# A change to a kernel

A Trainium2 kernel in raw Bass. Each change is traced through the code before it is run; then its result is given, and at the end why.

## The inputs

The reference program's inputs, by name, type and shape:

~~~text
L0_attn_x: float32 [4, 2048, 512]
L0_attn_mu_r: float32 [512]
L0_attn_mu_k: float32 [512]
L0_attn_mu_v: float32 [512]
L0_attn_wkv_w: float32 [512]
L0_attn_wkv_u: float32 [512]
L0_attn_Wr: float32 [512, 512]
L0_attn_Wk: float32 [512, 512]
L0_attn_Wv: float32 [512, 512]
L0_attn_Wo: float32 [512, 512]
L0_ffn_W1: float32 [2048, 512]
L0_ffn_W2: float32 [512, 2048]
L0_ffn_W3: float32 [2048, 512]
~~~

## The kernel

This version passes the check below. Parts that the changes do not touch are left out, as marked.

~~~python
from contextlib import ExitStack
import concourse.bass as bass
import numpy as np
from concourse import mybir
B, T, C, H = 4, 2048, 512, 2048
P = 128
N = 512
PAIRS = B * T // (2 * N)
PAIRS_PER_ROW = T // (2 * N)
KT = C // P
TT = N // P
FT = H // P
EPS = 1e-5
START = -1e38
R_UNITS = 6 * KT
# ... lines 16 to 23 left out
DOWN_A = [("wo", 0)]
# ... lines 25 to 32 left out
DOWN_B = [("w2", j) for j in range(FT)] + [("wo", c) for c in range(KT)]
ND = len(DOWN_A)
STEP_OF = {i: j for at in (SPREAD_AT, EXTRA_AT) for j, i in at.items()} | {ND - 2: FT, ND - 1: FT}
def down_splits(j):
    return [i for i in range(ND) if (i if i < 2 else STEP_OF[i - 2] + 1) == j]
# ... lines 38 to 51 left out
            order += [("w1", j + 1), ("w3", j + 1)]
    return order
SPLITS = first_splits()
SPLIT_AT = {u: n for n, u in enumerate(SPLITS)}
RAWS = first_raws()
RAW_AT = {u: n for n, u in enumerate(RAWS)}
RAW = 4
def freed_by(raw):
# ... lines 60 to 65 stand in the diff
    def dram(name, shape):
        return nc.dram_tensor(name, shape, f32, kind="Internal").ap()
    r_split = dram("r_split", [12, P, 2 * C])
    u_split = dram("u_split", [4 * FT, P, 2 * C])
    d_split = dram("d_split", [ND, P, 2 * C])
    spilled = dram("spilled", [ND, P, N])
    token_rows = dram("token_rows", [2, 2, N])
    half_turned = dram("half_turned", [FT * P, C])
    turned = dram("turned", [FT, P, C])
    ctx = ExitStack()
    with ctx:
        def sb(name, shape, dt=f32, stack=ctx):
            return stack.enter_context(nc.sbuf_tensor(name, shape, dt))
        def sem(name):
            return ctx.enter_context(nc.semaphore(name))
        gamma = [ctx.enter_context(nc.psum_tensor(f"gamma{i}", [P, N], f32)) for i in range(3)]
        alpha = ctx.enter_context(nc.psum_tensor("alpha", [P, N], f32))
        acc = [ctx.enter_context(nc.psum_tensor(f"acc{i}", [P, C], f32)) for i in range(TT)]
        r_bank = [gamma[0], alpha, gamma[2], gamma[1]]
        wring = [sb(f"wring{i}", [P, 2, C], f32r) for i in range(3)]
        wlast = sb("wlast", [P, 2, C // 2], f32r)
        vring = [sb(f"vring{i}", [P, 2, C], f32r) for i in range(2)]
        hid = [sb(f"hid{i}", [P, 2, N], f32r) for i in range(SLOTS)]
# ... lines 89 to 98 left out
        xs_high = sb("xs_high", [P, 7, 2, N], f32r)
        xs_low = sb("xs_low", [P, 7, 2, N], f32r)
        kvr = [None, sb("kvr1", [P, 3, KT, N])]
        with ExitStack() as early:
            x0 = sb("x0", [P, 2 * TT, C], f32, early)
        kvr[0] = sb("kvr0", [P, 3, KT, N])
        with ExitStack() as early:
            had = sb("had", [P, 2, P], f32, early)
# ... lines 107 to 113 stand in the diff
        attf = sb("attf", [P, N])
        pab = sb("pab", [P, 3, N + 1])
        res = sb("res", [P, TT, C])
        xrow = sb("xrow", [P, 2, C])
        tok = sb("tok", [P, 2, N])
        vec = sb("vec", [P, 5, KT])
        one_less_mu = sb("one_less_mu", [P, 3, KT])
        decay = sb("decay", [P, KT])
        exp_w = sb("exp_w", [P, KT])
        keep = sb("keep", [P, PAIRS + 1])
        keep3 = sb("keep3", [P, 3 * (2 * PAIRS + 1)])
        reset3 = sb("reset3", [P, 3 * (2 * PAIRS + 1)])
        half = sb("half", [P, TT])
        carry = sb("carry", [P, KT, 3])
        carry_kept = sb("carry_kept", [P, 3])
        stats = sb("stats", [P, 2 * TT, 6])
        mean_var = sb("mean_var", [P, 2 * TT, 2])
        var_eps = sb("var_eps", [P, TT])
        mean_rstd = sb("mean_rstd", [P, 2, 2, TT])
# ... lines 133 to 137 left out
        def counted(name, n):
            s = sem(name)
            per[s.name] = n
            return s
        vec_loaded, had_loaded = sem("vec_loaded"), sem("had_loaded")
        x0_loaded = [sem(f"x0_loaded{i}") for i in range(4)]
        xt0_loaded = [sem(f"xt0_loaded{i}") for i in range(2)]
        raw_loaded = [sem(f"raw_loaded{i}") for i in range(RAW)]
        w2_loaded = [sem(f"w2_loaded{i}") for i in range(W2_LOADS)]
        turned_loaded = [sem(f"turned_loaded{i}") for i in range(W2_LOADS)]
        half_stored, turned_stored = sem("half_stored"), sem("turned_stored")
        w_stored = [sem(f"w_stored{i}") for i in range(3)]
        last_stored = sem("last_stored")
        v_stored = [sem(f"v_stored{i}") for i in range(2)]
# ... lines 152 to 158 stand in the diff
        xt_loaded = counted("xt_loaded", 64)
        tok_stored = counted("tok_stored", 32)
        tok_loaded = counted("tok_loaded", 32)
        res_loaded = counted("res_loaded", 32)
        out_stored = counted("out_stored", 32)
        w2_psum = sem("w2_psum")
        r_done = counted("r_done", R_UNITS)
        r_bank_done = counted("r_bank_done", 18)
        u_done = counted("u_done", 7 * FT)
        da_done, db_done = counted("da_done", ND), counted("db_done", ND)
        acc_a_tile, acc_b_tile = counted("acc_a_tile", TT - 1), counted("acc_b_tile", TT - 1)
        w2_copied = sem("w2_copied")
        split_hi = sem("split_hi")
        decay_made = sem("decay_made")
        mix_prev, mix_hi = counted("mix_prev", R_UNITS), counted("mix_hi", R_UNITS)
        kvr_ready = counted("kvr_ready", R_UNITS)
# ... lines 175 to 177 left out
        ha_hi, hb_hi = counted("ha_hi", ND), counted("hb_hi", ND)
        wkv_exp = counted("wkv_exp", 32)
        split_lo = sem("split_lo")
        sum_made = sem("sum_made")
        rstd_ready = counted("rstd_ready", 2)
        const_made = sem("const_made")
        pro_step = sem("pro_step")
        mix_full, mix_lo = counted("mix_full", R_UNITS), counted("mix_lo", R_UNITS)
# ... lines 186 to 189 left out
        ha_lo, hb_lo = counted("ha_lo", ND), counted("hb_lo", ND)
# ... lines 191 to 193 left out
        out_ready = counted("out_ready", 2 * TT)
# ... lines 195 to 198 left out
        def wait(eng, s, t, k):
            value = t * per[s.name] + k
            if not isinstance(value, int) or value > 0:
                eng.wait_ge(s, value)
        block = ctx.enter_context(nc.Block())
        def over_pairs(eng, pair):
            pair(0)
            with eng.Fori(1, PAIRS - 1) as s:
                pair(s)
            pair(PAIRS - 1)
        def is_last(s):
            return isinstance(s, int) and s == PAIRS - 1
        def is_first(s):
            return isinstance(s, int) and s == 0
        def down_unit(unit):
            return unit[1] if unit[0] == "w2" else FT + unit[1]
        def split_place(unit):
            if unit[0] == "r":
                return wring[unit[1] % 3][:, :, :]
            if unit[0] == "d":
                return vring[unit[1] % 2][:, :, :]
            return wlast[:, :, :] if unit[2] == 3 else wring[unit[2]][:, :, :]
        def split_source(unit):
            if unit[0] != "u":
                return raw[RAW_AT[unit] % RAW][:, :]
            if unit[2] == 0:
                return raw[RAW_AT["w1", unit[1]] % RAW][:, :]
            if unit[2] == 3:
                return raw[RAW_AT["w3", unit[1]] % RAW][:, C // 2:]
# ... lines 228 to 248 left out
        def _(sp):
# ... lines 250 to 259 left out
            def d_from(unit):
                return d_split[down_unit(unit)].rearrange("p (a c) -> p a c", a=2)
            def load_r(r, n):
                if isinstance(r, int) and r <= 1:
                    s, k = stored_in(("r", n % 12))
                    sp.wait_ge(s, k)
                if n < 3:
                    if isinstance(r, int) and r == 1:
                        s, k = stored_in(("u", FT - 1, n))
                        sp.wait_ge(s, k)
                    wait(sp, u_done, r - 1, 7 * (FT - 1) + 2 * n + 2)
                else:
                    wait(sp, r_done, r, n - 2)
                sp.dma_start(wring[n % 3][:, :, :].bitcast(f32), r_from(n)).then_inc(w_loaded[n % 3], 16)
            def load_u(s, j, i):
                if isinstance(s, int) and s == 1:
                    e, k = stored_in(("u", j, i))
                    sp.wait_ge(e, k)
                if i == 3:
                    if j:
                        wait(sp, u_done, s, 7 * j)
                    else:
                        wait(sp, u_done, s - 1, 7 * FT)
                    sp.dma_start(wlast[:, :, :].bitcast(f32), u_from(j, i)).then_inc(last_loaded, 16)
                    return
                if j:
                    wait(sp, u_done, s, 7 * (j - 1) + 2 * i + 2)
                else:
                    wait(sp, r_done, s, R_UNITS - 2 + i)
                sp.dma_start(wring[i][:, :, :].bitcast(f32), u_from(j, i)).then_inc(w_loaded[i], 16)
            def load_down_a(s, i):
                if i < 2:
                    wait(sp, db_done, s - 1, ND - 1 + i)
                else:
                    wait(sp, da_done, s, i - 1)
                if isinstance(s, int) and s == 1:
                    e, k = stored_in(("d", i))
                    sp.wait_ge(e, k)
                sp.dma_start(vring[i % 2][:, :, :].bitcast(f32), d_from(DOWN_A[i])).then_inc(v_loaded[i % 2], 16)
            def load_down_b(s, i):
                if is_first(s):
                    e, k = stored_in(("d", DOWN_A.index(DOWN_B[i])))
                    sp.wait_ge(e, k)
                    e, k = stored_in(("d", ND - 2 + i % 2))
                    sp.wait_ge(e, k)
                if i < 2:
                    wait(sp, da_done, s, ND - 1 + i)
# ... lines 307 to 312 stand in the diff
            def store_att_b(s, c):
# ... lines 314 to 324 stand in the diff
                else:
                    wait(sp, stats_made, r - 1, 8)
                sp.dma_start(xrow[:, :, :], quarter(r, q)).then_inc(x_loaded, 16)
            def load_columns(r, kt):
                if kt == 0:
                    wait(sp, shift_ready, r, 1)
                sp.dma_start(xt[:, kt, 1:2 * N + 1], x_t[bass.ds(r * P, P), kt * 2 * N:(kt + 1) * 2 * N])\
                    .then_inc(xt_loaded, 16)
# ... lines 333 to 342 left out
            def load_residual(s, h):
                if h:
                    wait(sp, out_stored, s, 16)
                else:
                    wait(sp, out_stored, s - 1, 32)
                sp.dma_start(res[:, :, :], rows(x, s, h)).then_inc(res_loaded, 16)
            def store_out(s, h):
                wait(sp, out_ready, s, TT * (h + 1))
                sp.dma_start(rows(out, s, h), res[:, :, :]).then_inc(out_stored, 16)
            def first_half(s, j):
                if j == 0 and not is_last(s):
                    load_rows(s + 1, 0)
                if j == 1 and not is_first(s):
                    store_out(s - 1, 1)
                if not is_last(s):
# ... lines 358 to 365 left out
                if j == 7:
                    load_residual(s, 0)
                if j in (11, 14):
                    store_att_b(s, (j - 11) // 3)
            def next_units(s, j, i):
                if j + 1 < FT:
                    load_u(s, j + 1, i)
                elif not is_last(s):
                    if i < 3:
# ... lines 375 to 384 stand in the diff
                next_units(s, j, 1)
                if j:
                    store_hidden_b(s, j - 1)
# ... lines 388 to 423 stand in the diff
                    source = w_units["kvr"[name[1] // KT]][name[1] % KT]
                elif name[0] == "d":
                    kind, i = DOWN_A[name[1]]
                    source = turned[i] if kind == "w2" else w_units["wo"][i]
                    if kind == "w2":
                        sp.wait_ge(turned_stored, 16 * W2_LOADS)
                else:
                    source = w_units[name[0]][name[1]]
                if m >= RAW:
                    sp.wait_ge(split_lo, freed_by(RAWS[m - RAW]) + 1)
                sp.dma_start(raw[m % RAW][:, :], source).then_inc(raw_loaded[m % RAW], 16)
            raws = [0]
            def store_split(unit):
                n = SPLIT_AT[unit]
                sp.wait_ge(split_lo, n + 1)
                to = r_from(unit[1]) if unit[0] == "r" else d_from(DOWN_A[unit[1]]) if unit[0] == "d" \
# ... lines 440 to 444 left out
            def first_up_step(j):
# ... lines 446 to 449 left out
                if j:
                    store_hidden_b(0, j - 1)
# ... lines 452 to 483 left out
            def first_down_step(n):
# ... lines 485 to 495 left out
                if 12 <= n + 3 < R_UNITS:
                    load_r(0, n + 3)
                if n + 3 >= R_UNITS:
                    store_split(("u", 0, n + 3 - R_UNITS))
# ... lines 500 to 518 left out
            for n in range(R_UNITS):
                first_down_step(n)
            def pair(s):
                for j in range(FT):
                    if is_first(s):
                        first_up_step(j)
                    else:
                        up_step(s, j)
                if is_first(s):
                    for i in down_splits(FT):
                        store_split(("d", i))
                    load_u(1, 0, 3)
# ... lines 531 to 538 stand in the diff
                wait(pool, var_ready, r, h + 1)
                wait(pool, tok_stored, r - 1, 16 * (h + 1))
                pool.tensor_tensor(mean_rstd[:, h, 1, :], var_eps[:, :], half[:, :], ALU.pow).then_inc(rstd_ready, 1)
            def lo(unit):
                pool.wait_ge(split_hi, SPLIT_AT[unit] + 1)
                to = split_place(unit)
                pool.tensor_tensor(to[:, 1, :], split_source(unit), to[:, 0, :].bitcast(f32), ALU.subtract)\
                    .then_inc(split_lo, 1)
            def make_sums(j):
                w1, w3 = (raw[RAW_AT[name, j] % RAW] for name in ("w1", "w3"))
# ... lines 549 to 583 left out
            with pool.Fori(2, PAIRS) as r:
# ... lines 585 to 587 left out
        def _(pe):
            def wait_split(unit):
                pe.wait_ge(split_lo, SPLIT_AT[unit] + 1)
            def up_weights(s, j, i):
                if is_first(s):
                    wait_split(("u", j, i))
                elif i == 3:
                    pe.wait_ge(last_loaded, 16 * ((s - 1) * FT + j + 1))
                else:
                    pe.wait_ge(w_loaded[i], 16 * ((s - 1) * 24 + 12 + j + 1))
                return wlast if i == 3 else wring[i]
            def r_weights(r, n):
                if isinstance(r, int) and r == 0:
                    if n < 12:
                        wait_split(("r", n))
                    else:
                        pe.wait_ge(w_loaded[n % 3], 16 * ((n - 12) // 3 + 1))
                else:
                    pe.wait_ge(w_loaded[n % 3], 16 * ((r - 1) * 24 + 4 + n // 3 + 1))
                return wring[n % 3]
            def down_a_weights(s, i):
                if is_first(s):
                    wait_split(("d", i))
                else:
# ... lines 612 to 617 stand in the diff
                i, half_unit = LEFT_AT[piece]
                bank = alpha if piece == 2 else gamma[(j + 2) % 3] if piece in (5, 3) else gamma[j % 3]
                fresh = piece in (1, 2, 5)
                w = up_weights(s, j, i)
                if piece == 1:
                    if j == 0:
                        wait(pe, xs_hi, s, 7)
                        wait(pe, xs_lo, s, 7)
                        wait(pe, kvr_ready, s, R_UNITS - 3)
                    elif j == 1:
                        wait(pe, kvr_ready, s, R_UNITS)
                    else:
                        wait(pe, gate_b_sum, s, j - 1)
                elif piece == 2:
                    if j == 0:
                        wait(pe, kvr_ready, s, R_UNITS - 2)
                    else:
                        wait(pe, gate_a_sum, s, j)
                elif piece == 5:
                    if j == 0:
                        wait(pe, kvr_ready, s, R_UNITS - 1)
# ... lines 639 to 651 left out
                last.then_inc(u_done, 1)
            def down_tile(w, a, tt, first, final):
                col = slice(tt * P, (tt + 1) * P)
                pe.matmul(acc[tt][:, :], a[:, 0, col], w[:, 0, :], start=first, stop=False)
                pe.matmul(acc[tt][:, :], a[:, 1, col], w[:, 0, :], start=False, stop=False)
                return pe.matmul(acc[tt][:, :], a[:, 0, col], w[:, 1, :], start=False, stop=final)
            def down_a(s, i, tiles):
# ... lines 659 to 662 left out
                for tt in tiles:
                    if i == 0:
                        wait(pe, out_ready, s - 1, TT + tt + 1)
                    last = down_tile(w, hid[i % SLOTS], tt, i == 0, i == ND - 1)
                    if tt == TT - 1:
                        last.then_inc(da_done, 1)
                    elif i == ND - 1:
                        last.then_inc(acc_a_tile, 1)
            def down_b(s, i):
                wait(pe, hb_hi, s, i + 1)
                wait(pe, hb_lo, s, i + 1)
                w = down_b_weights(s, i)
                for tt in range(TT):
                    if i == 0:
                        wait(pe, out_ready, s, tt + 1)
                    last = down_tile(w, hid[(i + ND) % SLOTS], tt, i == 0, i == ND - 1)
                    if tt == TT - 1:
                        last.then_inc(db_done, 1)
                    elif i == ND - 1:
                        last.then_inc(acc_b_tile, 1)
            def up_step(s, j):
# ... lines 684 to 699 left out
                if j in EXTRA_AT:
                    down_a(s, EXTRA_AT[j], range(TT))
            def r_unit(r, n):
# ... lines 703 to 707 left out
                for m in range(KT):
                    if kt == 0 and g:
                        wait(pe, kvr_ready, r, KT * (g - 1) + m + 1)
                    elif kt == 0:
                        if m == 0:
                            wait(pe, ha_full, r - 1, FT)
                        elif m == 1:
# ... lines 715 to 724 left out
                    elif kt == KT - 1:
                        last.then_inc(r_bank_done, 1)
            def turn_across_tiles():
                for j in range(FT):
                    pe.wait_ge(turned_loaded[j * W2_LOADS // FT], 16)
                    pe.wait_ge(w2_copied, FT + j + 1 - TT)
                    pe.matmul(acc[j % TT][:, :], had[:, 1, :], fly[0][:, j, :], start=True, stop=True)\
                        .then_inc(w2_psum, 1)
            pe.wait_ge(had_loaded, 16)
            for j in range(FT):
                pe.wait_ge(w2_loaded[j * W2_LOADS // FT], 16)
                if j >= TT:
                    pe.wait_ge(w2_copied, j + 1 - TT)
                pe.matmul(acc[j % TT][:, :], had[:, 0, :], fly[0][:, j, :], start=True, stop=True).then_inc(w2_psum, 1)
# ... lines 739 to 741 left out
            for n in range(12, R_UNITS):
                r_unit(0, n)
            def pair(s):
                for j in range(FT):
                    up_step(s, j)
                down_a(s, ND - 2, range(TT))
                if not is_last(s):
                    r_unit(s + 1, 0)
                down_a(s, ND - 1, range(TT))
                if not is_last(s):
                    for n in range(1, 4):
                        r_unit(s + 1, n)
                for i in range(ND):
                    down_b(s, i)
                    if not is_last(s):
# ... lines 757 to 760 left out
        def _(act):
            def mix_first(r, n):
# ... lines 763 to 770 left out
                elif n < 2:
# ... lines 772 to 774 left out
                act.activation(mixf[n % MIX_AHEAD], xt[:, kt, h * N:(h + 1) * N], ACT.Copy,
                               scale=one_less_mu[:, q, kt:kt + 1]).then_inc(mix_prev, 1)
            def mix_second(r, n):
# ... lines 778 to 780 left out
                elif n < 2:
# ... lines 782 to 784 left out
                act.activation(mix[n % MIX_AHEAD][:, 0, :], mixf[n % MIX_AHEAD], ACT.Copy).then_inc(mix_hi, 1)
            def evacuate(r, g):
                h, q = divmod(g, 3)
                for m in range(KT):
# ... lines 789 to 794 left out
                    act.activation(kvr[h][:, q, m, :], r_bank[m][:, :], ACT.Tanh if q == 2 else ACT.Copy,
                                   scale=0.5 if q == 2 else 1.0).then_inc(kvr_ready, 1)
            def copy_sum(s, j, piece, to):
                wait(act, u_done, s, 7 * j + PIECES.index(piece) + 1)
                bank = gamma[(j + 2) % 3] if piece == 5 else gamma[j % 3]
                act.activation(to, bank[:, :], ACT.Copy).then_inc(u_copied, 1)
            def gate_b_tanh(s, j):
                wait(act, gate_b_sum, s, j + 1)
                wait(act, fb_stored, s, 16 * j)
                act.activation(fb, u_two[j % 2], ACT.Tanh, scale=0.5).then_inc(tanh_b, 1)
            def gate_a_tanh(s, j):
# ... lines 806 to 808 left out
                act.activation(fa[j % 2], p_one[j % 2], ACT.Tanh, scale=0.5).then_inc(tanh_a, 1)
            def hidden_a_hi(s, i):
                kind, c = DOWN_A[i]
                if kind == "w2":
                    wait(act, ha_full, s, c + 1)
                else:
                    wait(act, att_full, s, c + 1)
                if i >= SLOTS:
                    wait(act, da_done, s, i + 1 - SLOTS)
                else:
                    wait(act, db_done, s - 1, ND - (1, 2, 1)[i])
# ... lines 820 to 831 stand in the diff
                act.activation(e_two[:, :, :], z[:, :, :], ACT.Relu, scale=-1.0).then_inc(wkv_exp, 1)
            def exponentials(r, w):
                for i, of in enumerate((e_one, e_two)):
                    wait(act, wkv_exp, r, 4 * w + i + 1)
                    act.activation(of[:, :, :], of[:, :, :], ACT.Exp, scale=-1.0).then_inc(wkv_exp, 1)
            def right_hi(r, k):
                i = RIGHT_ORDER[k]
                if isinstance(r, int) and r == 0:
                    act.wait_ge(turned_stored, 16 * W2_LOADS)
                to = xs_high[:, i, :, :]
                if k < 3:
                    if k == 0:
                        wait(act, xt_ready, r, 4)
                    wait(act, u_done, r - 1, 7 * FT)
                    kt, h = {0: (0, 0), 1: (2, 0), 5: (2, 1)}[i]
                    of = xt[:, kt:kt + 2, 1 + h * N:1 + (h + 1) * N]
                else:
                    wait(act, xs_made, r, {3: 1, 2: 2, 4: 3, 6: 4}[i])
                    of = right_f[:, i, :, :]
                act.activation(to, of, ACT.Copy).then_inc(xs_hi, 1)
            def split_high(unit):
# ... lines 853 to 861 left out
                if unit[0] == "u":
                    if unit[1]:
                        wait(act, u_done, 0, 7 * (unit[1] - 1) + min(2 * unit[2] + 2, 7))
                    elif unit[2] < 3:
                        wait(act, r_done, 0, R_UNITS - 2 + unit[2])
                if unit[0] == "d" and before is not None:
                    wait(act, da_done, 0, unit[1] - 1)
                act.activation(split_place(unit)[:, 0, :], split_source(unit), ACT.Copy).then_inc(split_hi, 1)
            def up_step(s, j):
                first = is_first(s)
# ... lines 872 to 874 left out
                if j == 0 or j == 1:
                    if j == 0:
                        wait(act, r_done, s, R_UNITS)
# ... lines 878 to 912 left out
            def turn(s):
                last = is_last(s)
                if not last:
                    mix_first(s + 1, 0)
                if is_first(s):
# ... lines 918 to 922 left out
                hidden_a_hi(s, ND - 1)
# ... lines 924 to 929 left out
            def down_step(s, n):
                with_r, with_d = not is_last(s), not (isinstance(s, int) and s < 0)
                r = s + 1
                if with_r:
                    if n % KT == KT - 1:
                        evacuate(r, n // KT)
                    if n + MIX_AHEAD < R_UNITS:
                        mix_second(r, n + MIX_AHEAD)
# ... lines 938 to 954 stand in the diff
            act.activation(decay[:, :], exp_w[:, :], ACT.Copy, scale=-1.0).then_inc(decay_made, 1)
            act.wait_ge(const_made, 2)
            split_high(("r", 0))
            split_high(("r", 1))
            for j in range(FT):
                if j == 4:
                    mix_first(0, 0)
                act.wait_ge(w2_psum, j + 1)
                act.activation(fly[1][:, j, :], acc[j % TT][:, :], ACT.Copy,
                               scale=0.5 / float(np.sqrt(H))).then_inc(w2_copied, 1)
# ... lines 965 to 968 left out
                elif j == 4 + MIX_AHEAD:
                    split_high(("r", 2))
                elif j == 5 + MIX_AHEAD:
                    mix_first(0, MIX_AHEAD)
            for n in range(R_UNITS):
# ... lines 974 to 976 left out
                if n == 11:
                    act.wait_ge(half_stored, 16 * W2_LOADS)
                    for i in range(FT):
                        act.wait_ge(w2_psum, FT + i + 1)
                        act.activation(fly[1][:, i, :], acc[i % TT][:, :], ACT.Copy).then_inc(w2_copied, 1)
                if n + 3 >= R_UNITS:
                    split_high(("u", 0, n + 3 - R_UNITS))
            def pair(s):
# ... lines 985 to 987 left out
                for n in range(R_UNITS):
# ... lines 989 to 991 left out
        def _(dve):
            def wide(a):
                return a.broadcast_to([P, 2, N])
            def token_stats(r, h, q):
                first = isinstance(r, int) and r == 0
# ... lines 997 to 1007 left out
            def add_eps(r, h):
                tiles = slice(TT * h, TT * h + TT)
                wait(dve, mean_var_made, r, TT * h + TT)
# ... lines 1011 to 1018 left out
            def centre(r, h, pair):
                if pair == 0:
                    if isinstance(r, int) and r == 0:
                        dve.wait_ge(xt0_loaded[h], 16)
                    else:
                        wait(dve, xt_loaded, r - 1, 64)
                    wait(dve, tok_loaded, r, 16 * (h + 1))
                a = columns(h, pair)
                dve.tensor_tensor(a, a, wide(tok[:, 0:1, :]), ALU.subtract).then_inc(centred, 1)
            def scale(r, h, pair):
                wait(dve, centred, r, 2 * h + pair + 1)
                if h == 0 and pair == 1:
                    wait(dve, tok_stored, r, 32)
                a = columns(h, pair)
                dve.tensor_tensor(a, a, wide(tok[:, 1:2, :]), ALU.mult).then_inc(xt_ready, 1)
# ... lines 1034 to 1049 left out
            def right_made(r, i):
                ak, bk = (xt[:, 0:2, 1 + h * N:1 + (h + 1) * N] for h in range(2))
                ak_far, bk_far = (xt[:, 2:4, 1 + h * N:1 + (h + 1) * N] for h in range(2))
                t_one, t_two, t_three, t_four = (right_f[:, k, :, :] for k in (3, 2, 4, 6))
                if i == 0:
                    wait(dve, u_done, r - 1, 7 * FT)
                    if isinstance(r, int) and r == 0:
                        dve.wait_ge(turned_stored, 16 * W2_LOADS)
                    wait(dve, xt_ready, r, 4)
                if i == 0:
                    dve.tensor_tensor(t_one, bk, ak, ALU.subtract).then_inc(xs_made, 1)
                elif i == 1:
                    wait(dve, xs_made, r, 1)
                    dve.tensor_tensor(t_two, bk_far, t_one, ALU.subtract).then_inc(xs_made, 1)
                elif i == 2:
                    dve.tensor_tensor(t_three, bk_far, bk, ALU.subtract).then_inc(xs_made, 1)
                else:
                    wait(dve, xs_made, r, 2)
                    dve.tensor_tensor(t_four, ak_far, t_two, ALU.subtract).then_inc(xs_made, 1)
            def right_lo(r, k):
                i = RIGHT_ORDER[k]
                wait(dve, xs_hi, r, k + 1)
                if k < 3:
                    kt, h = {0: (0, 0), 1: (2, 0), 5: (2, 1)}[i]
                    of = xt[:, kt:kt + 2, 1 + h * N:1 + (h + 1) * N]
                else:
                    wait(dve, xs_made, r, 4)
                    of = right_f[:, i, :, :]
                dve.tensor_tensor(xs_low[:, i, :, :], of, xs_high[:, i, :, :].bitcast(f32), ALU.subtract)\
                    .then_inc(xs_lo, 1)
            def wkv(r, w_item, stage):
# ... lines 1081 to 1095 left out
                elif stage == 1:
# ... lines 1097 to 1099 left out
                elif stage == 3:
# ... lines 1101 to 1105 left out
                elif stage == 4:
# ... lines 1107 to 1110 left out
                elif stage == 5:
# ... lines 1112 to 1116 left out
                elif stage == 6:
                    wait(dve, wkv_step, r, at + 8)
                    dve.reciprocal(z[:, 1, :], z[:, 1, :]).then_inc(wkv_step, 1)
                elif stage == 7:
# ... lines 1121 to 1130 left out
                    elif w_item > KT:
                        wait(dve, att_stored, r, 16 * (c))
                    dve.scalar_tensor_tensor(attf[:, :], th, 1.0, z[:, 0, :], ALU.add, ALU.mult).then_inc(att_full, 1)
            def hidden_a_lo(s, i):
                kind, c = DOWN_A[i]
                wait(dve, ha_hi, s, i + 1)
                m = hid[i % SLOTS]
                dve.tensor_tensor(m[:, 1, :], fa[c % 2] if kind == "w2" else attf[:, :], m[:, 0, :].bitcast(f32),
# ... lines 1139 to 1150 stand in the diff
                wait(dve, gate_a, s, j + 1)
                dve.tensor_tensor(fa[j % 2], fa[j % 2], gamma[j % 3][:, :], ALU.mult).then_inc(ha_full, 1)
            def gate_a_added(s, j):
                wait(dve, u_copied, s, 4 * j + 1)
                wait(dve, u_done, s, 7 * j + 2)
                dve.tensor_tensor(p_one[j % 2], p_one[j % 2], alpha[:, :], ALU.add).then_inc(gate_a_sum, 1)
            def gate_a_applied(s, j):
                wait(dve, tanh_a, s, j + 1)
# ... lines 1159 to 1167 left out
            def b_added(s, j):
                wait(dve, u_copied, s, 4 * j + 4)
                dve.tensor_tensor(u_three, u_three, p_five, ALU.add).then_inc(lin_b_sum, 1)
                wait(dve, u_done, s, 7 * j + 6)
                dve.tensor_tensor(u_two[j % 2], u_two[j % 2], gamma[(j + 2) % 3][:, :], ALU.add)\
                    .then_inc(gate_b_sum, 1)
            def recurrence(s, j, slot):
                w_item, stage = divmod(3 * j + slot, 8)
                wkv(s, 1 + w_item, stage)
            def normalisation(r, j):
                if j == 0:
                    wait(dve, mix_full, r - 1, R_UNITS)
# ... lines 1180 to 1185 left out
                if j in (9, 11):
                    centre(r, 0, (j - 9) // 2)
                if j in (10, 12):
                    scale(r, 0, (j - 10) // 2)
            def up_step(s, j):
# ... lines 1191 to 1203 left out
                if not is_last(s):
                    normalisation(s + 1, j)
                b_added(s, j)
                if j in (2, 4, 6, 8) and not is_last(s):
                    wait(dve, stats_made, s + 1, j)
                gate_a_applied(s, j)
                if j in (2, 4, 6, 8) and not is_last(s):
                    token_mean_var((j - 2) // 4, (j - 2) // 2 % 2)
            def turn(s):
                last = is_last(s)
# ... lines 1214 to 1220 left out
                hidden_a_lo(s, ND - 1)
# ... lines 1222 to 1227 left out
            def add_residual(s, h, tiles):
                for tt in tiles:
                    if tt < TT - 1:
                        wait(dve, acc_b_tile if h else acc_a_tile, s, tt + 1)
                    else:
                        wait(dve, db_done if h else da_done, s, ND)
                    if tt == 0:
                        wait(dve, res_loaded, s, 16 * (h + 1))
                    dve.tensor_tensor(res[:, tt, :], res[:, tt, :], acc[tt][:, :], ALU.add).then_inc(out_ready, 1)
            def down_step(s, n):
                with_r, with_d = not is_last(s), not (isinstance(s, int) and s < 0)
                r = s + 1
                if with_r:
                    if n + MIX_AHEAD + 1 < R_UNITS:
                        mix_item(r, n + MIX_AHEAD + 1)
# ... lines 1243 to 1263 stand in the diff
            dve.wait_ge(pro_step, 4)
            dve.memset(keep[:, 0:PAIRS + 1:PAIRS_PER_ROW], 0.0).then_inc(pro_step, 1)
            every = slice(0, 2 * PAIRS + 1, 2 * PAIRS_PER_ROW)
            dve.memset(keep3[:, :].rearrange("p (s a) -> p s a", a=3)[:, every, :], 0.0).then_inc(pro_step, 1)
            dve.memset(reset3[:, :].rearrange("p (s a) -> p s a", a=3)[:, every, 0], START).then_inc(pro_step, 1)
            dve.memset(carry[:, :, 0], START).then_inc(pro_step, 1)
            dve.memset(xt[:, :, 0], 0.0).then_inc(shift_ready, 1)
            for q in range(2):
# ... lines 1272 to 1285 left out
            for pair in range(2):
                centre(0, 0, pair)
                scale(0, 0, pair)
# ... lines 1289 to 1293 left out
            mix_item(0, MIX_AHEAD)
            for n in range(R_UNITS):
                down_step(-1, n)
            def pair(s):
                for j in range(FT):
                    up_step(s, j)
                turn(s)
                for n in range(R_UNITS):
# ... lines 1302 to 1308 stand in the diff
    return np.ascontiguousarray(w.reshape(P, FT, KT, P).transpose(1, 3, 2, 0)).reshape(FT, P, KT * P)
def kernel(L0_attn_x, L0_attn_mu_r, L0_attn_mu_k, L0_attn_mu_v, L0_attn_wkv_w, L0_attn_wkv_u,
           L0_attn_Wr, L0_attn_Wk, L0_attn_Wv, L0_attn_Wo, L0_ffn_W1, L0_ffn_W2, L0_ffn_W3):
    import concourse.bacc as bacc
    from concourse.bass_utils import run_bass_kernel_spmd
    weights = {
        "k": _square_units(np.asarray(L0_attn_Wk)), "v": _square_units(np.asarray(L0_attn_Wv)),
        "r": _square_units(np.asarray(L0_attn_Wr)), "wo": _square_units(np.asarray(L0_attn_Wo)),
# ... lines 1317 to 1326 left out
    arrays = {
        "x": np.ascontiguousarray(tokens),
        "x_t": np.ascontiguousarray(tokens.reshape(PAIRS, 2 * N, KT, P).transpose(0, 3, 2, 1))
               .reshape(PAIRS * P, KT * 2 * N),
# ... lines 1331 to 1340 left out
~~~

## The check

Each version is built for the chip and then run in the instruction-level simulator with its race detector on. The run must end, and the outputs must be finite and agree with the reference within bounds. A version can fail by a data race, a semaphore race, a deadlock, NaN or inf, wrong values, a read of memory that it has not written, or a refusal by the build. The simulator fills memory that was never written with NaN and refuses most reads of bytes that still belong to an earlier tile.

## Change 1, to the kernel above

~~~diff
--- before.py
+++ after.py
@@ -60,6 +60,14 @@
     return SPLIT_AT[("u", raw[1], 0) if raw[0] == "w1" else ("u", raw[1], 3) if raw[0] == "w3" else raw]
 WK = 12
 SLOTS = 3
+HIDB = 4
+ADD_A_AT = {1: (0, 1), 2: (2, 3)}
+CENTRE_AT, SCALE_AT = {3: 0, 5: 1}, {4: 0, 6: 1}
+WKV_LAST_AT, WKV_FIRST_AT = 3, 11
+MADE_AT = {8: 0, 10: 1, 12: 2, 14: 3}
+HIGH_AT = {8: 0, 9: 1, 10: 2, 11: 3, 13: 4, 15: 5, 17: 6}
+LOW_AT = {9: 0, 11: 1, 13: 2, 16: 3, 19: 4, 20: 5, 21: 6}
+LAST_RING = 5
 def build(nc, x, x_t, w_units, vectors, hadamard, out):
     f32, f32r = mybir.dt.float32, mybir.dt.float32r
     ALU, ACT = mybir.AluOpType, mybir.ActivationFunctionType
@@ -107,7 +115,7 @@
         sums = sb("sums", [P, 4, C // 2])
         xt = sb("xt", [P, KT, 2 * N + 1])
         raw = [sb(f"raw{i}", [P, C]) for i in range(RAW)]
-        hidb = [raw[i] for i in range(SLOTS)]
+        hidb = [raw[i] for i in range(HIDB)]
         z = sb("z", [P, 2, N])
         e = sb("e", [P, 4, N])
         e_one, e_two = e[:, 0:2, :], e[:, 2:4, :]
@@ -152,7 +160,7 @@
         w_loaded = [sem(f"w_loaded{i}") for i in range(3)]
         last_loaded = sem("last_loaded")
         v_loaded = [sem(f"v_loaded{i}") for i in range(2)]
-        hidb_loaded = [sem(f"hidb_loaded{i}") for i in range(SLOTS)]
+        hidb_loaded = [sem(f"hidb_loaded{i}") for i in range(HIDB)]
         fb_stored = counted("fb_stored", 16 * FT)
         att_stored = counted("att_stored", 16 * KT)
         x_loaded = counted("x_loaded", 64)
@@ -307,6 +315,17 @@
                 else:
                     wait(sp, db_done, s, i - 1)
                 sp.dma_start(vring[i % 2][:, :, :].bitcast(f32), d_from(DOWN_B[i])).then_inc(v_loaded[i % 2], 16)
+            def load_down_last(s, i):
+                slot, turn_ = i % LAST_RING, i // LAST_RING
+                if i < 2:
+                    wait(sp, da_done, s, ND - 1 + i)
+                elif i < LAST_RING:
+                    wait(sp, u_done, s, 7 * (FT - 1) + 2 * (slot - 2) + 2)
+                else:
+                    wait(sp, db_done, s, i + 1 - LAST_RING)
+                place, loaded = (vring, v_loaded) if slot < 2 else (wring, w_loaded)
+                k = slot if slot < 2 else slot - 2
+                sp.dma_start(place[k][:, :, :].bitcast(f32), d_from(DOWN_B[i])).then_inc(loaded[k], 16)
             def store_hidden_b(s, j):
                 wait(sp, hb_full, s, j + 1)
                 sp.dma_start(spilled[j], fb).then_inc(fb_stored, 16)
@@ -314,11 +333,11 @@
                 wait(sp, att_full, s, KT + c + 1)
                 sp.dma_start(spilled[FT + c], attf[:, :]).then_inc(att_stored, 16)
             def load_hidden_b(s, i):
-                if i < SLOTS:
+                if i < HIDB:
                     wait(sp, fb_stored, s, 16 * (i + 1))
                 else:
-                    wait(sp, hb_lo, s, i - 2)
-                sp.dma_start(hidb[i % SLOTS][:, :], spilled[i]).then_inc(hidb_loaded[i % SLOTS], 16)
+                    wait(sp, hb_lo, s, i + 1 - HIDB)
+                sp.dma_start(hidb[i % HIDB][:, :], spilled[i]).then_inc(hidb_loaded[i % HIDB], 16)
             def load_rows(r, q):
                 if q:
                     wait(sp, stats_made, r, 2 * q)
@@ -375,10 +394,12 @@
                         load_r(s + 1, i)
                     else:
                         load_u(s + 1, 0, 3)
+                elif i < 3:
+                    load_down_last(s, 2 + i)
             def next_down(s, j):
                 for i in (SPREAD_AT.get(j), EXTRA_AT.get(j)):
                     if i is not None:
-                        load_down_a(s, i + 2) if i + 2 < ND else load_down_b(s, i + 2 - ND)
+                        load_down_a(s, i + 2)
             def up_step(s, j):
                 next_units(s, j, 0)
                 first_half(s, j)
@@ -388,36 +409,42 @@
                 next_units(s, j, 2)
                 next_units(s, j, 3)
                 next_down(s, j)
+                if j >= FT - 2:
+                    for i in range(2 * (j + 2 - FT), 2 * (j + 3 - FT)):
+                        load_hidden_b(s, i)
             def down_step(s, n):
-                with_r, with_d = not is_last(s), not (isinstance(s, int) and s < 0)
-                if with_d:
-                    if n == 0:
-                        store_hidden_b(s, FT - 1)
-                        load_hidden_b(s, 0)
-                        load_hidden_b(s, 1)
-                    if n == 1:
-                        load_hidden_b(s, 2)
-                        store_att_b(s, 2)
-                if with_r:
-                    if n + 3 < R_UNITS:
-                        load_r(s + 1, n + 3)
-                    elif with_d:
-                        load_u(s + 1, 0, n + 3 - R_UNITS)
-                if with_d:
+                if n == 0:
+                    store_hidden_b(s, FT - 1)
+                    if is_first(s):
+                        for i in range(HIDB):
+                            load_hidden_b(s, i)
+                if n == 1:
+                    store_att_b(s, 2)
+                if is_last(s):
+                    if n < 2:
+                        load_down_last(s, n)
+                    elif n - 2 + LAST_RING < ND:
+                        load_down_last(s, n - 2 + LAST_RING)
+                else:
                     if n < 2:
                         load_down_b(s, n)
                     if 4 <= n < 2 + ND:
                         load_down_b(s, n - 2)
-                    if n >= 2 + ND and with_r:
+                    if n >= 2 + ND:
                         load_down_a(s + 1, n - 2 - ND)
-                    if SLOTS <= n < ND:
-                        load_hidden_b(s, n)
-                    if n == 6:
-                        store_out(s, 0)
-                    if n == 9:
-                        store_att_b(s, 3)
-                    if n == 10:
-                        load_residual(s, 1)
+                if HIDB <= n + 2 < ND:
+                    load_hidden_b(s, n + 2)
+                if not is_last(s):
+                    if n + 3 < R_UNITS:
+                        load_r(s + 1, n + 3)
+                    else:
+                        load_u(s + 1, 0, n + 3 - R_UNITS)
+                if n == 4:
+                    store_out(s, 0)
+                if n == 12:
+                    store_att_b(s, 3)
+                if n == 10:
+                    load_residual(s, 1)
             def load_raw(m):
                 name = RAWS[m]
                 if name[0] == "r":
@@ -531,8 +558,11 @@
                 for n in range(R_UNITS):
                     down_step(s, n)
             over_pairs(sp, pair)
-            store_out(PAIRS - 1, 1)
-            wait(sp, out_stored, PAIRS - 1, 32)
+            for tt in range(TT):
+                wait(sp, out_ready, PAIRS - 1, TT + tt + 1)
+                sp.dma_start(out[((2 * PAIRS - 1) * TT + tt) * P:((2 * PAIRS - 1) * TT + tt + 1) * P, :],
+                             res[:, tt, :]).then_inc(out_stored, 16)
+            wait(sp, out_stored, PAIRS - 1, 16 + 16 * TT)
         @block.gpsimd
         def _(pool):
             def inverse_root(r, h):
@@ -612,6 +642,13 @@
                     pe.wait_ge(v_loaded[i % 2], 16 * (s * 20 - 10 + i // 2 + 1))
                 return vring[i % 2]
             def down_b_weights(s, i):
+                if is_last(s):
+                    slot, turn_ = i % LAST_RING, i // LAST_RING
+                    if slot < 2:
+                        pe.wait_ge(v_loaded[slot], 16 * (s * 20 + turn_ + 1))
+                        return vring[slot]
+                    pe.wait_ge(w_loaded[slot - 2], 16 * ((s - 1) * 24 + 12 + FT + turn_ + 1))
+                    return wring[slot - 2]
                 pe.wait_ge(v_loaded[i % 2], 16 * (s * 20 + i // 2 + 1))
                 return vring[i % 2]
             def product(s, j, piece):
@@ -820,12 +857,12 @@
                 act.activation(hid[i % SLOTS][:, 0, :], fa[c % 2] if kind == "w2" else attf[:, :],
                                ACT.Copy).then_inc(ha_hi, 1)
             def hidden_b_hi(s, i):
-                act.wait_ge(hidb_loaded[i % SLOTS], 16 * (s * HIDB_TURNS[i % SLOTS] + i // SLOTS + 1))
+                act.wait_ge(hidb_loaded[i % HIDB], 16 * (s * HIDB_TURNS[i % HIDB] + i // HIDB + 1))
                 if i >= SLOTS:
                     wait(act, db_done, s, i + 1 - SLOTS)
                 else:
                     wait(act, da_done, s, ND - 2 + i)
-                act.activation(hid[(i + ND) % SLOTS][:, 0, :], hidb[i % SLOTS][:, :], ACT.Copy).then_inc(hb_hi, 1)
+                act.activation(hid[(i + ND) % SLOTS][:, 0, :], hidb[i % HIDB][:, :], ACT.Copy).then_inc(hb_hi, 1)
             def rectified(r, w):
                 wait(act, exp_arg, r, 2 * w + 2)
                 act.activation(e_one[:, :, :], z[:, :, :], ACT.Relu).then_inc(wkv_exp, 1)
@@ -938,17 +975,19 @@
                     if n + MIX_AHEAD + 1 < R_UNITS:
                         mix_first(r, n + MIX_AHEAD + 1)
                 if with_d:
-                    if 2 <= n < 2 + ND:
-                        hidden_b_hi(s, n - 2)
-                    if n == 1:
+                    if 1 <= n < 1 + ND:
+                        hidden_b_hi(s, n - 1)
+                    if n == WKV_LAST_AT + 1:
                         rectified(s, 7)
+                    if n == WKV_LAST_AT + 2:
                         exponentials(s, 7)
                 if with_r:
-                    if n == 11:
+                    if n == WKV_FIRST_AT + 1:
                         rectified(r, 0)
+                    if n == WKV_FIRST_AT + 2:
                         exponentials(r, 0)
-                    if 13 <= n < 20:
-                        right_hi(r, n - 13)
+                    if n in HIGH_AT:
+                        right_hi(r, HIGH_AT[n])
             act.wait_ge(vec_loaded, 16)
             act.activation(exp_w[:, :], vec[:, 3, :], ACT.Exp).then_inc(decay_made, 1)
             act.wait_ge(decay_made, 1)
@@ -1139,12 +1178,12 @@
                                   ALU.subtract).then_inc(ha_lo, 1)
             def hidden_b_lo(s, i):
                 wait(dve, hb_hi, s, i + 1)
-                if i == ND - 1 - 2 * SLOTS:
+                if i == ND - 1 - 2 * HIDB:
                     wait(dve, att_stored, s, 16 * (KT - 1))
-                if i == ND - 1 - SLOTS:
+                if i == ND - 1 - HIDB:
                     wait(dve, att_stored, s, 16 * KT)
                 m = hid[(i + ND) % SLOTS]
-                dve.tensor_tensor(m[:, 1, :], hidb[i % SLOTS][:, :], m[:, 0, :].bitcast(f32),
+                dve.tensor_tensor(m[:, 1, :], hidb[i % HIDB][:, :], m[:, 0, :].bitcast(f32),
                                   ALU.subtract).then_inc(hb_lo, 1)
             def hidden_a(s, j):
                 wait(dve, u_done, s, 7 * j + 7)
@@ -1243,21 +1282,24 @@
                     if n + MIX_AHEAD < R_UNITS:
                         mix_rest(r, n + MIX_AHEAD)
                 if with_d:
-                    if n in (2, 3):
-                        add_residual(s, 0, range(2 * n - 4, 2 * n - 2))
-                    if 2 <= n < 2 + ND:
-                        hidden_b_lo(s, n - 2)
-                if with_r and n < 4:
-                    centre(r, 1, n // 2) if n % 2 == 0 else scale(r, 1, n // 2)
-                if with_d and n < 8:
-                    wkv(s, 7, n)
+                    if 1 <= n < 1 + ND:
+                        hidden_b_lo(s, n - 1)
+                    if n in ADD_A_AT:
+                        add_residual(s, 0, ADD_A_AT[n])
                 if with_r:
-                    if 10 <= n < 18:
-                        wkv(r, 0, n - 10)
-                    if 13 <= n < 17:
-                        right_made(r, n - 13)
-                    if n >= 17:
-                        right_lo(r, n - 17)
+                    if n in CENTRE_AT:
+                        centre(r, 1, CENTRE_AT[n])
+                    if n in SCALE_AT:
+                        scale(r, 1, SCALE_AT[n])
+                if with_d and 0 <= n - WKV_LAST_AT < 8:
+                    wkv(s, 7, n - WKV_LAST_AT)
+                if with_r:
+                    if 0 <= n - WKV_FIRST_AT < 8:
+                        wkv(r, 0, n - WKV_FIRST_AT)
+                    if n in MADE_AT:
+                        right_made(r, MADE_AT[n])
+                    if n in LOW_AT:
+                        right_lo(r, LOW_AT[n])
             dve.memset(half[:, :], -0.5).then_inc(const_made, 1)
             for table, value in ((keep, 1.0), (keep3, 1.0), (reset3, 0.0), (carry, 0.0)):
                 dve.memset(table[:], value).then_inc(pro_step, 1)
@@ -1302,7 +1344,7 @@
                     down_step(s, n)
                 add_residual(s, 1, range(TT))
             over_pairs(dve, pair)
-HIDB_TURNS = [len(range(i, ND, SLOTS)) for i in range(SLOTS)]
+HIDB_TURNS = [len(range(i, ND, HIDB)) for i in range(HIDB)]
 def _square_units(w):
     return np.ascontiguousarray(w.T).reshape(KT, P, C)
 def _up_units(w):
~~~

### Trace

1. Hunks in order.
 - Constants: HIDB=4, LAST_RING=5, and step tables ADD_A_AT, CENTRE_AT, SCALE_AT, WKV_*_AT, MADE_AT, HIGH_AT, LOW_AT.
 - `hidb` becomes raw[0..3], and hidb_loaded becomes four semaphores.
 - New `load_down_last` uses vring and wring as a five-slot ring for the last pair.
 - `load_hidden_b` uses modulus 4.
 - `next_units` and `next_down` are altered, and loads 0..3 move into up_step j=14, 15.
 - SP's down_step is reordered.
 - The final store is split into four DMAs on out_stored.
 - PE's `down_b_weights` gets a last-pair branch.
 - ACT: hidden_b_hi moves one step earlier, rectified and exponentials are split, right_hi goes by HIGH_AT.
 - DVE: the att_stored indices use HIDB, and down_step is rescheduled.
 - HIDB_TURNS uses 4.

2. Sizes: PAIRS=8, KT=4, TT=4, FT=16, ND=20, R_UNITS=24. No SBUF tensor grows, because raw[3] already exists (RAW=4).

3. Does a fourth hidb slot overwrite raw[3] while a weight split still reads it? In pair 0 SP issues the hidden loads at `if n == 0:`, after `store_split(("d", i))` for down_splits(16). Each such store waits `split_lo >= n+1`. Later pairs load at j=14, 15 behind `wait(sp, fb_stored, s, 16 * (i + 1))`, and that store follows DVE work issued after the previous pair's hb_lo. No conflict shows in the printed lines.

4. hidb ring counts. Load i=4 waits hb_lo 1, so hidden_b_lo(0) has released slot 0. A middle load, i=12, waits 9, and the last, i=19, waits 16. ACT waits `16 * (s * HIDB_TURNS[i % HIDB] + i // HIDB + 1)` with HIDB_TURNS = [5,5,5,5]: at s=0, i=4 this is 32, the second load of slot 0. The counts agree.

5. Spilled attention rows. hidden_b_lo(11) waits att_stored 48. Load 16 waits hb_lo 13, so it comes after that. hidden_b_lo(15) waits 64, and load 19 waits hb_lo 16, again after it. For spilled[15] no printed line waits for the full fb_stored count before load 15, in either version. Left-out lines may carry it, so this stays open with low weight.

6. The last-pair ring. Loads 0 and 1 go to vring behind da_done 19 and 20. Loads 2, 3, 4 go to wring behind u_done 7*15 + 2, 4, 6, the same release points that `load_r` uses for n<3. Load 5 waits db_done 1 and reuses slot 0; load 19 waits 15 and reuses slot 4, last used by unit 14. PE expects `16 * ((s - 1) * 24 + 12 + FT + turn_ + 1)`. By s=7 each wring slot has had 12 + 6*24 + 16 = 172 loads, counting pair 0's twelve as r_weights and up_weights do, and (7-1)*24+28 = 172. The counts match.

7. Final store. out_stored has 32 per pair. The last pair gets 16 from store_out(s,0) and 4*16 from the four DMAs, and the wait is for 16 + 64 = 80. The four DMAs read disjoint res tiles behind out_ready 5..8, so this closes too.

8. The steady schedule. centre(r,1) and scale(r,1) run at DVE steps 3..6. wkv(s,7) runs at 3..10 and wkv(r,0) at 11..18, so z and e are not interleaved. hidden_b_hi(0) at step 1 waits da_done 18, whose last user of hid slot 2 was unit 17. add_residual follows hidden_b_lo(0) and (1), and PE's down_b(0) waits out_ready per tile. No cycle is visible for a middle pair.

9. Do the moved right-hand items still meet their producers? In a middle pair right_made runs at DVE 8, 10, 12, 14, while right_hi k=3..6 runs at ACT 11, 13, 15, 17 and waits xs_made 1..4. right_lo k=3 at 16 waits xs_made 4. All producers come earlier there.

10. The same tables also apply to the prologue, `down_step(-1, n)` with r=0. DVE prints `for n in range(R_UNITS): down_step(-1, n)`. For ACT the call sits in lines 974-976, but right_hi itself has an r=0 case: `if isinstance(r, int) and r == 0: act.wait_ge(turned_stored, 16 * W2_LOADS)`. Its printed caller is down_step under with_r, which holds for s=-1.

11. When is turned_stored reached? ACT's prologue loop has `if n == 11:`, then `act.wait_ge(half_stored, 16 * W2_LOADS)` and sixteen activations from acc into `fly[1][:, i, :]`, each incrementing w2_copied. These follow `turn_across_tiles`, whose matmuls write w2_psum values FT+1..2*FT. They make the fully turned W2, which SP must store into `turned` before turned_stored can count. SP's issuing lines are left out, but load_raw reads `turned[i]` only behind `turned_stored, 16 * W2_LOADS`, and half_stored belongs to the earlier half-turned pass. So the full count needs ACT's step-11 block.

12. The old ACT schedule called right_hi at `13 <= n < 20`, so its first wait on turned_stored came at n=13, after the n=11 block on the same in-order queue. The new `HIGH_AT = {8: 0, ...}` calls right_hi(0, 0) at n=8. ACT then waits at step 8 for a store of data that ACT itself writes at step 11. ACT's queue is strict FIFO in the Trainium skill's ScalarE/TensorE queue description, so later activations cannot pass the wait.

13. Could PE or SP finish that store without ACT? PE's second pass itself waits `w2_copied, FT + j + 1 - TT`. For j=0..3 the values 13..16 come from the first pass, but j=4 needs 17, the first copy of ACT's step-11 block. The store also needs fly[1] rewritten, and ACT alone does that. Nothing else increments w2_copied in printed lines.

14. DVE has the same inversion: `MADE_AT = {8: 0, ...}` puts right_made(0, 0), with `dve.wait_ge(turned_stored, 16 * W2_LOADS)`, at step 8 instead of 13. DVE stops there, so mix items for later units are not made, PE's r_unit sequence starves, and SP's loads stop behind r_done. No engine is left to raise turned_stored.

15. Weighing: the open point of step 5 is only possible and would arise later, in pair 0's down phase. The prologue cycle holds on every schedule: ACT step 8 waits for turned_stored, turned_stored needs ACT step 11. The guard for r=0 is correct for memory, but its place in program order is now ahead of its own producer. The forecast is that the run stops in the prologue with ACT and DVE waiting on turned_stored for ever. The remaining doubt is in the left-out lines around ACT's prologue loop.

Verdict before the run: it deadlocks (chance of passing: 4 in 100).

### Result

The version deadlocked.

~~~text
DeadlockException: Deadlock detected!
simulate(): machine quiescent with 6 timeline(s) still parked — deadlock:
  Core 0: PL waits for ACT, ACT waits for SP, SP waits for PL.
  The program has branches, so an instruction said to be still to come may never run.
  Core 0: PL is stuck at I-1834 (TensorTensor, kernel.py:575): split_hi (Sem155) is 11 and must be >= 12. ACT I-8755 (Activation, kernel.py:906) would add 1, but comes 3 instructions after I-8750, where ACT is stuck; 84 more instructions would add to it.
  Core 0: ACT is stuck at I-8750 (EventSemaphore, just before kernel.py:888): turned_stored (Sem121) is 0 and must be >= 64. SP I-145 (DMACopy, kernel.py:503) would add 16, but comes 2 instructions after I-141, where SP is stuck; 3 more instructions would add to it.
  Core 0: SP is stuck at I-141 (DMACopy, kernel.py:468): split_lo (Sem167) is 11 and must be >= 12. PL I-1834 (TensorTensor, kernel.py:575) would add 1, but PL is stuck at it; 84 more instructions would add to it.
  Core 0: PE is stuck at I-2402 (EventSemaphore, just before kernel.py:757): split_lo (Sem167) is 11 and must be >= 12. PL I-1834 (TensorTensor, kernel.py:575) would add 1, but PL is stuck at it; 84 more instructions would add to it.
  Core 0: DVE is stuck at I-11526 (EventSemaphore, just before kernel.py:1099): turned_stored (Sem121) is 0 and must be >= 64. SP I-145 (DMACopy, kernel.py:503) would add 16, but comes 2 instructions after I-141, where SP is stuck; 3 more instructions would add to it.
~~~

## Trying a fix

Steps 12 and 14 found it: ACT and DVE stop on `turned_stored`, 0 of 64, in prologue step 8. The message closes the loop sooner: `split_lo` 11 of 12 holds SP, and Pool needs `split_hi` 12 from ACT. The prologue needs its former right-hand steps; other pairs keep the tables.

~~~diff
--- before.py
+++ after.py
@@ -987,6 +987,8 @@
                     if n == WKV_FIRST_AT + 2:
                         exponentials(r, 0)
-                    if n in HIGH_AT:
+                    if with_d and n in HIGH_AT:
                         right_hi(r, HIGH_AT[n])
+                    if not with_d and 13 <= n < 20:
+                        right_hi(r, n - 13)
             act.wait_ge(vec_loaded, 16)
             act.activation(exp_w[:, :], vec[:, 3, :], ACT.Exp).then_inc(decay_made, 1)
@@ -1297,8 +1299,12 @@
                     if 0 <= n - WKV_FIRST_AT < 8:
                         wkv(r, 0, n - WKV_FIRST_AT)
-                    if n in MADE_AT:
+                    if with_d and n in MADE_AT:
                         right_made(r, MADE_AT[n])
-                    if n in LOW_AT:
+                    if with_d and n in LOW_AT:
                         right_lo(r, LOW_AT[n])
+                    if not with_d and 13 <= n < 17:
+                        right_made(r, n - 13)
+                    if not with_d and n >= 17:
+                        right_lo(r, n - 17)
             dve.memset(half[:, :], -0.5).then_inc(const_made, 1)
             for table, value in ((keep, 1.0), (keep3, 1.0), (reset3, 0.0), (carry, 0.0)):
~~~

With `with_d` false, ACT and DVE first wait on `turned_stored` at step 13, after ACT's step-11 copies. All seven high and low items and four made items still run once, so no count changes. The main risk is a second fault that the prologue hid, in the new down phase or the last-pair ring, where left-out waits matter; the counts recomputed there agree. Chance of passing: 77 in 100.

The patched version passed the check.

The pass confirms that returning the prologue's `right_hi`, `right_made` and `right_lo` to their former steps cures the deadlock; the version was not run on a chip. It gives up the change's earlier right-hand items at `r = 0` only, and the other pairs keep the tables. The ACT and DVE hunks were tested together, so neither is proven alone.

## Why change 1 failed

The rule comes from code and message: a wait must not stand, in its own queue, ahead of an instruction its producer needs. Before the change both waits stood at step 13. ACT's wait then came after its `n == 11` block and after the twelfth split, whose call is left out but which the message puts 3 instructions after ACT's stop. In later pairs `r >= 1` skips both waits.

A chip would hang too: the Trainium skill calls ScalarE's and VectorE's queues strict FIFO, and the counts cannot arrive. Not run.

The trace in hindsight. The forecast was right, and step 12 decided it.

The edge it followed, through the `n == 11` block and `w2_copied`, is not the one the message names. The link from `turned_stored` to that block rests on SP lines left out, so the claim in step 11 is likely, not shown.

Step 14 is false in "SP's loads stop behind r_done" and "PE's r_unit sequence starves" for want of mix items: SP and PE both stand at `split_lo` 11, needing 12.

Step 5's doubt over `spilled[15]` stays in the patched version, which passed, so no race was reported there. The counts in steps 4, 6, 7 and 8 recount.

To carry over. When a step table is retimed and the same function also runs as a prologue, look for waits that only the first trip makes (`r == 0`). Check that each still comes after everything on its own queue that its producer, through any other engine, depends on.
